# A change to a kernel

A Trainium2 kernel in raw Bass. Each change is traced through the code before it is run; then its result is given, and at the end why.

## The inputs

From the reference program:

~~~python
kernel_name = 'mk_dlrm_tower_d1_rec_r8_6693c5'
~~~

The reference program's inputs, by name, type and shape:

~~~text
r_dense_t: float32 [512, 256]
ids: int32 [512, 26]
tbl_0: float32 [12500, 64]
tbl_1: float32 [1000, 64]
tbl_2: float32 [12500, 64]
tbl_3: float32 [1000, 64]
tbl_4: float32 [1000, 64]
tbl_5: float32 [1000, 64]
tbl_6: float32 [12500, 64]
tbl_7: float32 [125000, 64]
tbl_8: float32 [1250, 64]
tbl_9: float32 [125000, 64]
tbl_10: float32 [125000, 64]
tbl_11: float32 [1250, 64]
tbl_12: float32 [12500, 64]
tbl_13: float32 [1250, 64]
tbl_14: float32 [12500, 64]
tbl_15: float32 [1000, 64]
tbl_16: float32 [1250, 64]
tbl_17: float32 [1250, 64]
tbl_18: float32 [1250, 64]
tbl_19: float32 [12500, 64]
tbl_20: float32 [1250, 64]
tbl_21: float32 [1250, 64]
tbl_22: float32 [1250, 64]
tbl_23: float32 [12500, 64]
tbl_24: float32 [12500, 64]
tbl_25: float32 [1250, 64]
W_top1: float32 [768, 512]
b_top1: float32 [512]
W_top2: float32 [512, 256]
b_top2: float32 [256]
W_top3: float32 [256, 1]
L0_rec_Wd: float32 [128, 256]
L0_rec_gd: float32 [128]
L0_rec_bd: float32 [128]
L0_rec_Ws: float32 [128, 64]
L0_rec_gs: float32 [128]
L0_rec_bs: float32 [128]
L0_rec_Wsi: float32 [32, 26]
L0_rec_gsi: float32 [32]
L0_rec_bsi: float32 [32]
L0_rec_Wl: float32 [512, 528]
L0_rec_gl: float32 [512]
L0_rec_bl: float32 [512]
~~~

## The kernel

This version passes the check below.

~~~python
from contextlib import ExitStack
import numpy as np
import concourse.bass as bass
from concourse import mybir
F32 = mybir.dt.float32
BF16 = mybir.dt.bfloat16
I32 = mybir.dt.int32
U32 = mybir.dt.uint32
ALU = mybir.AluOpType
ACT = mybir.ActivationFunctionType
AX = mybir.AxisListType
P = 128
BATCH, NT, D = 512, 26, 64
DENSE, E, PROJ = 256, 128, 32
MAXD, KEEP = 512, 384
F1, F2 = 512, 256
EPS = 1e-5
GROUPS = BATCH // P
HALF = P // 2
CHUNKS = HALF * NT // P
UNITS = 4
UB = HALF // UNITS
UNIT_CHUNKS = [range(0, 4), range(4, 7), range(7, 10), range(10, 13)]
COLS = PROJ + 2
SQ = PROJ // 8
SLOTS = PROJ // 4 + 1
LAST = SLOTS - 1
PAIR_SLOTS = [*range(SQ), LAST]
WS = len(PAIR_SLOTS)
SUMS = PROJ + COLS
NPAIR = (PROJ + 1) * PROJ // 2
PCH = 5
ZK, DK = KEEP // P, DENSE // P
MT1, MT2 = F1 // P, F2 // P
OT = MAXD // P
def a_pieces():
    out, off = [], 0
    for k in range(UNITS):
        unit = []
        for c in range(CHUNKS):
            lo = max(UB * k, (P * c) // NT)
            hi = min(UB * k + UB - 1, (P * c + P - 1) // NT)
            if lo <= hi:
                unit.append((c, lo, hi, off))
                off += hi - lo + 1
        out.append(unit)
    return out, off
PIECES, AB = a_pieces()
COL = {}
NCOL = 0
for _name, _n in (("wsT", E), ("ident", P), ("blk", P), ("eps", 1), ("gsr", E), ("gd", 1), ("bd", 1), ("gl", ZK),
                  ("bl", ZK), ("b1", MT1), ("b2", MT2), ("w3", MT2), ("grow", WS), ("gcol", WS), ("gI", PCH),
                  ("gJ", PCH), ("hI", PCH), ("hJ", PCH), ("one_row", 1), ("moved", SQ), ("own", AB),
                  ("wrow", CHUNKS * PROJ)):
    COL[_name] = (NCOL, NCOL + _n)
    NCOL += _n
def program(nc, t, out):
    ctx = ExitStack()
    with ctx:
        def sb(name, shape, dt=F32):
            return ctx.enter_context(nc.sbuf_tensor(name, shape, dt))
        def bank(name, shape):
            return ctx.enter_context(nc.psum_tensor(name, shape, F32))
        def sem(name):
            return ctx.enter_context(nc.semaphore(name))
        ids = sb("ids", [P, (GROUPS + 2) * 2 * CHUNKS], I32)
        cols = sb("cols", [P, NCOL])
        brow = sb("brow", [P, E + PROJ * NT])
        wdT = sb("wdT", [P, DK, E])
        denT = sb("denT", [P, DK, BATCH])
        w1d = sb("w1d", [P, DK, F1])
        w1z = sb("w1z", [P, ZK, F1])
        wf = sb("wf", [P, WS, MAXD])
        wlT = sb("wlT", [P, PCH, MAXD])
        ce = sb("ce", [P, 3, PCH, SUMS])
        w2 = sb("w2", [P, MT1, F2])
        loads = dict(ids=ids, cols=cols, late_cols=cols, wdT=wdT, denT=denT, w1d=w1d, w1z=w1z, wf=wf, wlT=wlT, ce=ce, w2=w2)
        early = COL["gsr"][0]
        first_loads = [("ids", [slice(None)]), ("cols", [slice(0, early)]), ("wdT", [slice(None)]), ("denT", [0, 1]),
                       ("late_cols", [slice(early, NCOL)]), ("w1d", [0, 1])]
        later_loads = [("ce", range(3)), ("wlT", range(PCH)), ("wf", range(WS)), ("w1z", range(ZK)),
                       ("w2", [slice(0, 2), slice(2, 4)])]
        BIAS_ROW = (HALF, 0)
        count = {name: 16 * len(parts) for name, parts in first_loads + later_loads}
        def of(name):
            return cols[:, COL[name][0]:COL[name][1]]
        def col(name, i=0, p0=0, p1=P):
            return cols[p0:p1, COL[name][0] + i:COL[name][0] + i + 1]
        ident = of("ident")
        base = ids[:, (GROUPS + 1) * 2 * CHUNKS:(GROUPS + 2) * 2 * CHUNKS]
        idx = sb("idx", [P, 2, 2 * CHUNKS], I32)
        mean = sb("mean", [P, 8])
        wsc = sb("wsc", [P, E])
        wse = sb("wse", [P, 2 * D])
        form = sb("form", [P, P])
        ypad = sb("ypad", [P, 2, E])
        nmean = sb("nmean", [P, CHUNKS])
        wcen = sb("wcen", [P, CHUNKS, PROJ])
        wbd = sb("wbd", [P, AB, PROJ])
        wdc = sb("wdc", [P, DK, E])
        jcol = sb("jcol", [P, PROJ])
        wsum = sb("wsum", [P, PROJ])
        wmean = sb("wmean", [P, 2])
        zeros = sb("zeros", [P, E + 512], BF16)
        xsq = sb("xsq", [P, GROUPS, E])
        xvar = sb("xvar", [P, GROUPS])
        xstd = sb("xstd", [P, GROUPS])
        xinv = sb("xinv", [P, GROUPS])
        xn = sb("xn", [P, GROUPS, E])
        xt = sb("xt", [P, BATCH])
        xone = sb("xone", [P, BATCH])
        dd = sb("dd", [P, MT1, BATCH])
        cm = sb("cm", [P, PCH, SUMS])
        cg = sb("cg", [P, 3, PCH])
        gg = sb("gg", [P, WS])
        fsum = sb("fsum", [P, WS])
        fmean = sb("fmean", [P, WS])
        emb = sb("emb", [P, CHUNKS, 2, D])
        embT = sb("embT", [P, 4, P])
        prod = sb("prod", [P, 4, P])
        var1 = sb("var1", [P, 8])
        std1 = sb("std1", [P, 8])
        inv1 = sb("inv1", [P, 8])
        embr = sb("embr", [P, CHUNKS, 2, D])
        aT = sb("aT", [P, 2, UB * PROJ])
        sq = [sb(f"sq{h}", [P, UB * PROJ]) for h in range(2)]
        var2 = [sb(f"var2{h}", [P, UB]) for h in range(2)]
        std2 = [sb(f"std2{h}", [P, UB]) for h in range(2)]
        inv2 = [sb(f"inv2{h}", [P, UB]) for h in range(2)]
        u = [[sb(f"u{k}{h}", [P, UB, COLS]) for h in range(2)] for k in range(2)]
        zt = sb("zt", [P, SLOTS, P])
        zsq = sb("zsq", [P, MAXD])
        varz = sb("varz", [P, 1])
        stdz = sb("stdz", [P, 1])
        invz = sb("invz", [P, 1])
        zn = sb("zn", [P, KEEP])
        zT = sb("zT", [P, ZK, P])
        h1s = sb("h1s", [P, MT1, P])
        h1 = sb("h1", [P, MT1, P])
        h2 = sb("h2", [P, MT2, P])
        yrow = sb("yrow", [1, BATCH])
        first_root = sb("first_root", [P, 1])
        b_tr = bank("b_tr", [P, 4, P])
        b_t = bank("b_t", [P, 4, P])
        b_a = bank("b_a", [P, 512])
        b_y = [bank(f"b_y{h}", [P, UB * PROJ]) for h in range(2)]
        b_z = bank("b_z", [P, 2, 512])
        b_f = bank("b_f", [P, OT, P])
        dd_banks = [b_y[0][:], b_y[1][:], b_z[:, 0, :], b_z[:, 1, :]]
        h1_banks = [b_tr, b_f]
        bf = b_f[:].rearrange("p a b -> p (a b)")
        loaded = {n: sem(f"loaded_{n}") for n in count}
        loaded_brow = sem("loaded_brow")
        gathered = [sem(f"gathered_{c}") for c in range(CHUNKS)]
        idx_ready = sem("idx_ready")
        chunk_free = sem("chunk_free")
        set_up = sem("set_up")
        wsc_ready = sem("wsc_ready")
        wsc_turned = sem("wsc_turned")
        wse_ready = sem("wse_ready")
        square_done = sem("square_done")
        form_ready = sem("form_ready")
        wdc_ready = sem("wdc_ready")
        dense_done = sem("dense_done")
        xvar_ready = sem("xvar_ready")
        xstd_ready = sem("xstd_ready")
        xn_ready = sem("xn_ready")
        x_turned = sem("x_turned")
        xt_ready = sem("xt_ready")
        tiles_cleared = sem("tiles_cleared")
        tiles_set = sem("tiles_set")
        xsum_done = sem("xsum_done")
        xone_ready = sem("xone_ready")
        wbd_ready = sem("wbd_ready")
        u_ones = sem("u_ones")
        cm_ready = sem("cm_ready")
        bias_ready = sem("bias_ready")
        sum_rows_done = sem("sum_rows_done")
        sum_rows_ready = sem("sum_rows_ready")
        wf_ready = sem("wf_ready")
        wf_scaled = sem("wf_scaled")
        fmean_ready = sem("fmean_ready")
        gg_ready = sem("gg_ready")
        dd_done = sem("dd_done")
        dd_ready = sem("dd_ready")
        emb_turned = sem("emb_turned")
        embT_ready = sem("embT_ready")
        form_done = sem("form_done")
        prod_ready = sem("prod_ready")
        sum1_ready = sem("sum1_ready")
        var1_ready = sem("var1_ready")
        std1_ready = sem("std1_ready")
        inv1_ready = sem("inv1_ready")
        embr_ready = sem("embr_ready")
        a_done = sem("a_done")
        aT_ready = sem("aT_ready")
        y_done = sem("y_done")
        sq_ready = sem("sq_ready")
        var2_ready = sem("var2_ready")
        std2_ready = sem("std2_ready")
        inv2_ready = sem("inv2_ready")
        u_ready = sem("u_ready")
        gram_done = sem("gram_done")
        zt_ready = sem("zt_ready")
        zt_x_ready = sem("zt_x_ready")
        pairs_done = sem("pairs_done")
        zt_seen = sem("zt_seen")
        zt_moved = sem("zt_moved")
        move_seen = sem("move_seen")
        zt_packed = sem("zt_packed")
        varz_ready = sem("varz_ready")
        stdz_ready = sem("stdz_ready")
        invz_ready = sem("invz_ready")
        zn_ready = sem("zn_ready")
        z_turned = sem("z_turned")
        zT_ready = sem("zT_ready")
        h1_summed = sem("h1_summed")
        h1_done = sem("h1_done")
        h1_ready = sem("h1_ready")
        h2_done = sem("h2_done")
        h2_ready = sem("h2_ready")
        out_done = sem("out_done")
        yrow_ready = sem("yrow_ready")
        stored = sem("stored")
        block = ctx.enter_context(nc.Block())
        def wait(eng, s, value):
            if not isinstance(value, int) or value > 0:
                eng.wait_ge(s, value)
        def upto(s, k):
            return UNITS * s + k + 1
        def walk(eng, slot, after_first=None):
            for k in range(UNITS):
                slot(0, k, True, False)
            if after_first:
                after_first()
            with eng.Fori(1, GROUPS) as s:
                for k in range(UNITS):
                    slot(s, k, True, True)
            for k in range(UNITS):
                slot(GROUPS, k, False, True)
        def earlier(s, k, back, cur, prev):
            return (s, k - back, cur) if k >= back else (s - 1, k - back + UNITS, prev)
        def gram_copy(k, h, r):
            q = 32 * (2 * (k % 2) + h)
            n = SLOTS if r < COLS - PROJ else SLOTS - 1
            b0 = HALF * h + UB * k
            src = b_z[q:q + PROJ, :, 0:8 * COLS].rearrange("p t (g c) -> p t g c", c=COLS)[:, :, :, r:r + 4 * (n - 1) + 1:4]
            dst = zt[32 * r:32 * r + PROJ, 0:n, b0:b0 + UB].rearrange("p s (t g) -> p t g s", t=2)
            return dst, src
        @block.sync
        def _(sp):
            for n, parts in first_loads:
                for part in parts:
                    src = t["cols" if n == "late_cols" else n]
                    sp.dma_start(loads[n][:, part], src[:, part]).then_inc(loaded[n], 16)
            for row in BIAS_ROW:
                sp.dma_start(brow[row:row + 1, :], t["brow"]).then_inc(loaded_brow, 16)
            later = [(n, part) for n, parts in later_loads for part in parts]
            for i, (n, part) in enumerate(later):
                if i % 2 == 0:
                    sp.wait_ge(gathered[i // 2], 32)
                sp.dma_start(loads[n][:, part], t[n][:, part]).then_inc(loaded[n], 16)
            sp.wait_ge(yrow_ready, GROUPS + 1)
            sp.dma_start(out.rearrange("b o -> o b"), yrow[0:1, :]).then_inc(stored, 16)
            sp.wait_ge(stored, 16)
        @block.gpsimd
        def _(pool):
            SPLIT = 7
            NI = 2 * CHUNKS
            for tile in (ypad[:], aT[:], zeros[:], jcol[:], zt[:, LAST, :]):
                nc.gpsimd.memset(tile, 0.0).then_inc(tiles_cleared, 1)
            pool.wait_ge(tiles_cleared, 5)
            nc.gpsimd.memset(jcol[:, 0:1], 1.0).then_inc(tiles_set, 1)
            nc.gpsimd.memset(yrow[:], 0.0).then_inc(yrow_ready, 1)
            for k in range(2):
                for h in range(2):
                    nc.gpsimd.memset(u[k][h][:, :, PROJ + 1], 1.0).then_inc(tiles_set, 1)
            pool.wait_ge(loaded["ids"], count["ids"])
            def index(s, late, count):
                lo, hi = (0, 2 * SPLIT) if not late else (2 * SPLIT, NI)
                at = bass.ds(s * NI + lo, hi - lo) if not isinstance(s, int) else slice(s * NI + lo, s * NI + hi)
                nc.gpsimd.tensor_tensor(idx[:, late, lo:hi], ids[:, at], base[:, lo:hi], ALU.add).then_inc(idx_ready, 1)
                pool.wait_ge(idx_ready, count)
            def gather(s, chunks, late):
                for c in chunks:
                    k = next(k for k in range(UNITS) if c in UNIT_CHUNKS[k])
                    if not isinstance(s, int):
                        pool.wait_ge(embr_ready, upto(s - 1, k))
                        pool.sem_inc(chunk_free, 1)
                    for h in range(2):
                        nc.gpsimd.indirect_dma_start(
                            emb[:, c, h, :], None, t["table"],
                            bass.IndirectOffsetOnAxis(ap=idx[:, late, 2 * c + h:2 * c + h + 1].bitcast(U32), axis=0),
                        ).then_inc(gathered[c], 16)
            index(0, 0, 1)
            index(0, 1, 2)
            gather(0, range(SPLIT), 0)
            gather(0, range(SPLIT, CHUNKS), 1)
            for c in range(SPLIT):
                pool.wait_ge(gathered[c], 32)
            index(1, 0, 3)
            with pool.Fori(1, GROUPS) as s:
                gather(s, range(SPLIT), 0)
                for c in range(SPLIT, CHUNKS):
                    pool.wait_ge(gathered[c], 32 * s)
                index(s, 1, 2 * s + 2)
                gather(s, range(SPLIT, CHUNKS), 1)
                for c in range(SPLIT):
                    pool.wait_ge(gathered[c], 32 * s + 32)
                index(s + 1, 0, 2 * s + 3)
        @block.tensor
        def _(pe):
            pe.wait_ge(wsc_ready, 1)
            nc.tensor.transpose(b_tr[:, 0, :], wsc[:], ident).then_inc(wsc_turned, 1)
            pe.wait_ge(wse_ready, 1)
            nc.tensor.matmul(b_t[:, 0, :], wse[:], wse[:], start=True, stop=True).then_inc(square_done, 1)
            pe.wait_ge(form_ready, 1)
            def dense_product():
                pe.wait_ge(wdc_ready, 1)
                pe.wait_ge(loaded["denT"], count["denT"])
                for g in range(GROUPS):
                    for i in range(DK):
                        mm = nc.tensor.matmul(b_f[:, g, :], denT[:, i, P * g:P * g + P], wdc[:, i, :], start=(i == 0), stop=(i == DK - 1))
                mm.then_inc(dense_done, 1)
            def first_layer_dense(blocks):
                pe.wait_ge(loaded["w1d"], count["w1d"])
                for m in blocks:
                    for i in range(DK):
                        mm = nc.tensor.matmul(dd_banks[m], w1d[:, i, P * m:P * m + P], denT[:, i, :], start=(i == 0), stop=(i == DK - 1))
                    mm.then_inc(dd_done, 1)
            def turn_x():
                pe.wait_ge(xn_ready, 1)
                for g in range(GROUPS):
                    mm = nc.tensor.transpose(b_f[:, g, :], xn[:, g, :], ident)
                mm.then_inc(x_turned, 1)
            def sum_x():
                pe.wait_ge(tiles_set, 1)
                pe.wait_ge(xt_ready, 1)
                nc.tensor.matmul(b_a[64:96, :], jcol[:], xt[:], start=True, stop=True).then_inc(xsum_done, 1)
            def sum_rows():
                pe.wait_ge(cm_ready, 1)
                pe.wait_ge(loaded["wlT"], count["wlT"])
                for c in range(PCH):
                    mm = nc.tensor.matmul(bf[0:SUMS], cm[:, c, :], wlT[:, c, :], start=(c == 0), stop=(c == PCH - 1))
                mm.then_inc(sum_rows_done, 1)
            def keep_warm(n):
                for i in range(n):
                    nc.tensor.matmul(b_t[:].rearrange("p a b -> p (a b)"), zeros[:, 0:E], zeros[:, E:], start=True, stop=True)
            def gram(s, k, h, prev):
                U = upto(s, k)
                pe.wait_ge(u_ready, 4 * U - 2 + 2 * h)
                if not prev and k == 0 and h == 0:
                    pe.wait_ge(tiles_set, 5)
                    pe.wait_ge(dd_ready, MT1)
                wait(pe, zt_ready, 2 * U - 5 + h)
                q = 32 * (2 * (k % 2) + h)
                uu = u[k % 2][h]
                for g in range(UB):
                    mm = nc.tensor.matmul(b_z[q:q + PROJ, g // 8, COLS * (g % 8):COLS * (g % 8) + COLS],
                                          uu[:, g, 0:PROJ], uu[:, g, :], start=True, stop=True)
                mm.then_inc(gram_done, 1)
            def slot(s, k, cur, prev):
                ms, mk, m_on = earlier(s, k, 1, cur, prev)
                gs_, gk, g_on = earlier(s, k, 2, cur, prev)
                if cur:
                    for i, c in enumerate(UNIT_CHUNKS[k]):
                        pe.wait_ge(gathered[c], 32 * (s + 1))
                        mm = nc.tensor.transpose(b_tr[:, i, :], emb[:, c].rearrange("p h d -> p (h d)"), ident)
                    mm.then_inc(emb_turned, 1)
                if m_on:
                    if not prev and k == 1:
                        pe.wait_ge(wbd_ready, 1)
                        pe.wait_ge(xone_ready, 1)
                    pe.wait_ge(embr_ready, upto(ms, mk))
                    for i, (c, lo, hi, off) in enumerate(PIECES[mk]):
                        nb = hi - lo + 1
                        o = (lo - UB * mk) * PROJ
                        mm = nc.tensor.matmul(b_a[:, o:o + nb * PROJ], embr[:, c].rearrange("p h d -> p (h d)"),
                                              wbd[:, off:off + nb, :].rearrange("p b q -> p (b q)"),
                                              start=(i == 0), stop=(i == len(PIECES[mk]) - 1), skip_group_check=True)
                    mm.then_inc(a_done, 1)
                if prev and k == 3:
                    pe.wait_ge(zn_ready, s)
                    for i in range(ZK):
                        mm = nc.tensor.transpose(b_f[:, i, :], zn[:, P * i:P * i + P], ident)
                    mm.then_inc(z_turned, 1)
                    if not cur:
                        keep_warm(5)
                if cur:
                    pe.wait_ge(embT_ready, upto(s, k))
                    wait(pe, prod_ready, upto(s, k) - 1)
                    for i, c in enumerate(UNIT_CHUNKS[k]):
                        mm = nc.tensor.matmul(b_t[:, i, :], embT[:, i, :], form[:], start=True, stop=True)
                    mm.then_inc(form_done, 1)
                if g_on:
                    gram(gs_, gk, 0, prev)
                if prev and k == 3:
                    pe.wait_ge(loaded["w1z"], count["w1z"])
                    pe.wait_ge(zT_ready, ZK * s)
                    for m in range(MT1):
                        for i in range(ZK):
                            mm = nc.tensor.matmul(h1_banks[m // 2][:, m, :], w1z[:, i, P * m:P * m + P], zT[:, i, :], start=(i == 0), stop=(i == ZK - 1))
                        if m % 2 == 1:
                            mm.then_inc(h1_done, 1)
                    if not cur:
                        keep_warm(5)
                if m_on:
                    if not prev and k == 1:
                        pe.wait_ge(bias_ready, 1)
                        pe.wait_ge(tiles_set, 1)
                        pe.wait_ge(dd_ready, 2)
                    wait(pe, u_ready, 4 * upto(ms, mk) - 4)
                    for h in range(2):
                        pe.wait_ge(aT_ready, 2 * upto(ms, mk) - 1 + h)
                        nc.tensor.matmul(b_y[h][:], ypad[:, h, :], aT[:, h, :], start=True, stop=True).then_inc(y_done, 1)
                if prev and k == 2:
                    pe.wait_ge(zt_packed, s)
                    pe.wait_ge(zt_x_ready, s)
                    pe.wait_ge(yrow_ready, s)
                    pe.wait_ge(wf_ready, WS)
                    for i, slot_ in enumerate(PAIR_SLOTS):
                        mm = nc.tensor.matmul(bf, zt[:, slot_, :], wf[:, i, :], start=(i == 0), stop=(i == WS - 1))
                    mm.then_inc(pairs_done, 1)
                    if not cur:
                        keep_warm(8)
                if prev and k == 3:
                    pe.wait_ge(loaded["w2"], count["w2"])
                    pe.wait_ge(h1_ready, 2 * s)
                    for m in range(MT2):
                        for i in range(MT1):
                            mm = nc.tensor.matmul(b_a[:, P * m:P * m + P], w2[:, i, P * m:P * m + P], h1[:, i, :], start=(i == 0), stop=(i == MT1 - 1))
                    mm.then_inc(h2_done, 1)
                if g_on:
                    gram(gs_, gk, 1, prev)
                if not cur and k < 2:
                    keep_warm((8, 12)[k])
                if prev and k == 3:
                    pe.wait_ge(h2_ready, s)
                    for i in range(MT2):
                        mm = nc.tensor.matmul(b_f[0:1, 0, :], col("w3", i), h2[:, i, :], start=(i == 0), stop=(i == MT2 - 1))
                    mm.then_inc(out_done, 1)
                if cur and not prev:
                    if k == 0:
                        sum_x()
                        first_layer_dense([2, 3])
                    if k == 2:
                        sum_rows()
            dense_product()
            first_layer_dense([0, 1])
            turn_x()
            walk(pe, slot)
        @block.scalar
        def _(act):
            act.wait_ge(loaded["cols"], count["cols"])
            nc.scalar.activation(first_root[:], col("eps"), ACT.Sqrt)
            act.wait_ge(wsc_turned, 1)
            nc.scalar.copy(wse[:], b_tr[:, 0, :]).then_inc(wse_ready, 1)
            def x_std():
                act.wait_ge(dense_done, 1)
                for g in range(GROUPS):
                    nc.scalar.activation(xsq[:, g, :], b_f[:, g, :], ACT.Square, accum_out=xvar[:, g:g + 1]).then_inc(xvar_ready, 1)
                act.wait_ge(xvar_ready, GROUPS)
                nc.scalar.activation(xstd[:], xvar[:], ACT.Sqrt, scale=1.0 / E, bias=col("eps")).then_inc(xstd_ready, 1)
            def first_layer_dense(blocks):
                act.wait_ge(loaded["late_cols"], count["late_cols"])
                for m in blocks:
                    act.wait_ge(dd_done, m + 1)
                    nc.scalar.activation(dd[:, m, :], dd_banks[m], ACT.Identity, bias=col("b1", m)).then_inc(dd_ready, 1)
            def x_columns():
                act.wait_ge(x_turned, 1)
                nc.scalar.activation(xt[:], bf, ACT.Identity, scale=col("gd"), bias=col("bd")).then_inc(xt_ready, 1)
            def pair_rows_scale(slots):
                act.wait_ge(loaded["wf"], count["wf"])
                act.wait_ge(gg_ready, 1)
                for i in slots:
                    nc.scalar.activation(wf[:, i, :], wf[:, i, :], ACT.Identity, scale=gg[:, i:i + 1],
                                         accum_out=fsum[:, i:i + 1]).then_inc(wf_scaled, 1)
            def pair_rows_centre(slots):
                act.wait_ge(fmean_ready, 1)
                for i in slots:
                    nc.scalar.activation(wf[:, i, :], wf[:, i, :], ACT.Identity, bias=fmean[:, i:i + 1]).then_inc(wf_ready, 1)
            def copy_gram(s, k, h):
                act.wait_ge(gram_done, 2 * upto(s, k) - 1 + h)
                if k == 0 and h == 0 and (not isinstance(s, int) or s > 0):
                    act.wait_ge(pairs_done, s)
                for r in range(4):
                    ins = nc.scalar.copy(*gram_copy(k, h, r))
                ins.then_inc(zt_ready, 1)
            def second_root(s, k, h):
                act.wait_ge(var2_ready, 2 * upto(s, k) - 1 + h)
                nc.scalar.activation(std2[h][:], var2[h][:], ACT.Sqrt, scale=1.0 / PROJ, bias=col("eps")).then_inc(std2_ready, 1)
            def slot(s, k, cur, prev):
                ms, mk, m_on = earlier(s, k, 1, cur, prev)
                gs_, gk, g_on = earlier(s, k, 2, cur, prev)
                hs, hk, h_on = earlier(s, k, 3, cur, prev)
                if cur:
                    n = len(UNIT_CHUNKS[k])
                    act.wait_ge(emb_turned, upto(s, k))
                    nc.scalar.copy(embT[:, 0:n, :], b_tr[:, 0:n, :]).then_inc(embT_ready, 1)
                if g_on and k != 3:
                    second_root(gs_, gk, 1)
                if m_on:
                    act.wait_ge(a_done, upto(ms, mk))
                    if not prev and k == 1:
                        act.wait_ge(tiles_set, 1)
                    for h in range(2):
                        p = slice(HALF * h, HALF * h + HALF)
                        nc.scalar.copy(aT[p, h, :], b_a[p, :]).then_inc(aT_ready, 1)
                if prev and k == 3:
                    act.wait_ge(z_turned, s)
                    for i in range(ZK):
                        nc.scalar.activation(zT[:, i, :], b_f[:, i, :], ACT.Identity, scale=col("gl", i), bias=col("bl", i)).then_inc(zT_ready, 1)
                if h_on and hk == 0:
                    copy_gram(hs, hk, 0)
                    at = slice(P * hs, P * hs + P) if isinstance(hs, int) else bass.ds(P * hs, P)
                    if not prev:
                        act.wait_ge(tiles_set, 1)
                        act.wait_ge(xone_ready, 1)
                    nc.scalar.copy(zt[64:96, LAST, :], xone[64:96, at]).then_inc(zt_x_ready, 1)
                if h_on:
                    copy_gram(hs, hk, 1)
                if g_on and gk > 0:
                    copy_gram(gs_, gk, 0)
                if cur:
                    n = 2 * len(UNIT_CHUNKS[k])
                    act.wait_ge(var1_ready, upto(s, k))
                    nc.scalar.activation(std1[:, 0:n], var1[:, 0:n], ACT.Sqrt).then_inc(std1_ready, 1)
                if prev and k == 3:
                    for m in (0, 2):
                        act.wait_ge(h1_summed, 2 * s - 1 + m // 2)
                        nc.scalar.activation(h1[:, m:m + 2, :], h1s[:, m:m + 2, :], ACT.Relu).then_inc(h1_ready, 1)
                if m_on:
                    for h in range(2):
                        act.wait_ge(y_done, 2 * upto(ms, mk) - 1 + h)
                        nc.scalar.activation(sq[h][:], b_y[h][:], ACT.Square).then_inc(sq_ready, 1)
                    second_root(ms, mk, 0)
                    if k == 2:
                        second_root(ms, mk, 1)
                if prev and k == 2:
                    act.wait_ge(pairs_done, s)
                    nc.scalar.activation(zsq[:], bf, ACT.Square, accum_out=varz[:]).then_inc(varz_ready, 1)
                    act.wait_ge(varz_ready, s)
                    nc.scalar.activation(stdz[:], varz[:], ACT.Sqrt, scale=1.0 / MAXD, bias=col("eps")).then_inc(stdz_ready, 1)
                if prev and k == 3:
                    act.wait_ge(h2_done, s)
                    for m in range(MT2):
                        ins = nc.scalar.activation(h2[:, m, :], b_a[:, P * m:P * m + P], ACT.Relu, bias=col("b2", m))
                    ins.then_inc(h2_ready, 1)
                if cur and not prev:
                    if k == 0:
                        first_layer_dense([2, 3])
                    if k == 2:
                        pair_rows_scale(range(SQ))
                    if k == 3:
                        pair_rows_centre(range(SQ))
            x_std()
            first_layer_dense([0, 1])
            x_columns()
            walk(act, slot)
        @block.vector
        def _(dve):
            step = [0]
            def done(ins):
                step[0] += 1
                ins.then_inc(set_up, 1)
                dve.wait_ge(set_up, step[0])
            def ready(ins, s):
                ins.then_inc(s, 1)
                dve.wait_ge(s, 1)
            v = nc.vector
            dve.wait_ge(loaded["cols"], count["cols"])
            done(v.tensor_reduce(mean[:, 0:1], of("wsT"), AX.X, ALU.add))
            done(v.tensor_scalar(mean[:, 1:2], mean[:, 0:1], -1.0 / E, None, ALU.mult))
            ready(v.tensor_scalar(wsc[:], of("wsT"), mean[:, 1:2], None, ALU.add), wsc_ready)
            dve.wait_ge(loaded["wdT"], count["wdT"])
            done(v.tensor_reduce(mean[:, 2:4], wdT[:], AX.X, ALU.add))
            done(v.tensor_scalar(mean[:, 4:6], mean[:, 2:4], -1.0 / E, None, ALU.mult))
            for i in range(DK):
                ins = v.tensor_scalar(wdc[:, i, :], wdT[:, i, :], mean[:, 4 + i:5 + i], None, ALU.add)
            ready(ins, wdc_ready)
            dve.wait_ge(square_done, 1)
            ready(v.scalar_tensor_tensor(out=form[:], in0=b_t[:, 0, :], scalar=1.0 / E, in1=of("blk"), op0=ALU.mult, op1=ALU.mult), form_ready)
            dve.wait_ge(loaded["late_cols"], count["late_cols"])
            wrow = of("wrow").rearrange("p (c q) -> p c q", q=PROJ)
            done(v.tensor_reduce(nmean[:], wrow, AX.X, ALU.add))
            done(v.tensor_scalar(nmean[:], nmean[:], -1.0 / PROJ, None, ALU.mult))
            done(v.tensor_tensor(wcen[:], wrow, nmean[:].unsqueeze(2).broadcast_to([P, CHUNKS, PROJ]), ALU.add))
            for unit in PIECES:
                for c, lo, hi, off in unit:
                    nb = hi - lo + 1
                    ins = v.tensor_tensor(wbd[:, off:off + nb, :], wcen[:, c:c + 1, :].broadcast_to([P, nb, PROJ]),
                                          cols[:, COL["own"][0] + off:COL["own"][0] + off + nb].unsqueeze(2).broadcast_to([P, nb, PROJ]), ALU.mult)
            ready(ins, wbd_ready)
            def projection_weights():
                dve.wait_ge(tiles_set, 1)
                gsr = COL["gsr"]
                for h in range(2):
                    p = slice(64 * h, 64 * h + 64)
                    ins = v.tensor_tensor(ypad[p, h, :], wsc[p, :], cols[p, gsr[0]:gsr[1]], ALU.mult)
                dve.wait_ge(loaded_brow, 32)
                rows = [slice(r, r + 1) for r in BIAS_ROW]
                for h, r in enumerate(rows):
                    v.tensor_copy(ypad[r, h, :], brow[r, 0:E])
                    ins = v.tensor_reduce(wsum[r, :], brow[r, E:].rearrange("p (q n) -> p q n", n=NT), AX.X, ALU.add)
                done(ins)
                for r in rows:
                    ins = v.tensor_reduce(wmean[r, 0:1], wsum[r, :], AX.X, ALU.add)
                done(ins)
                for r in rows:
                    ins = v.tensor_scalar(wmean[r, 1:2], wmean[r, 0:1], -1.0 / PROJ, None, ALU.mult)
                done(ins)
                for h, r in enumerate(rows):
                    ins = v.tensor_scalar(aT[r, h, :].rearrange("p (b q) -> p b q", q=PROJ), wsum[r, :].unsqueeze(1).broadcast_to([1, UB, PROJ]),
                                          wmean[r, 1:2], None, ALU.add)
                ready(ins, bias_ready)
            def x_scale():
                dve.wait_ge(xstd_ready, 1)
                done(v.reciprocal(xinv[:], xstd[:]))
                v.tensor_tensor(xn[:], b_f[:], xinv[:].unsqueeze(2).broadcast_to([P, GROUPS, E]), ALU.mult).then_inc(xn_ready, 1)
            def x_rows():
                dve.wait_ge(xsum_done, 1)
                ready(v.tensor_scalar(xone[64:96, :], b_a[64:96, :], col("one_row", 0, 64, 96), None, ALU.add), xone_ready)
            def sum_coefficients():
                ready(v.tensor_tensor(gg[:], of("gcol"), of("grow"), ALU.mult), gg_ready)
                dve.wait_ge(loaded["ce"], count["ce"])
                v.tensor_tensor(cg[:, 0, :], of("gI"), of("hJ"), ALU.mult)
                v.tensor_tensor(cg[:, 1, :], of("gJ"), of("hI"), ALU.mult)
                done(v.tensor_tensor(cg[:, 2, :], of("hI"), of("hJ"), ALU.mult))
                for c in range(PCH):
                    ins = v.tensor_scalar(cm[:, c, :], ce[:, 0, c, :], cg[:, 0, c:c + 1], None, ALU.mult)
                done(ins)
                for j in (1, 2):
                    for c in range(PCH):
                        ins = v.scalar_tensor_tensor(out=cm[:, c, :], in0=ce[:, j, c, :], scalar=cg[:, j, c:c + 1], in1=cm[:, c, :],
                                                     op0=ALU.mult, op1=ALU.add)
                    if j == 1:
                        done(ins)
                ready(ins, cm_ready)
            def pair_means():
                dve.wait_ge(wf_scaled, SQ)
                v.tensor_scalar(fmean[:, 0:SQ], fsum[:, 0:SQ], -1.0 / MAXD, None, ALU.mult).then_inc(fmean_ready, 1)
            def last_pair_rows():
                r, L = slice(0, SUMS), slice(WS - 1, WS)
                dve.wait_ge(sum_rows_done, 1)
                done(v.scalar_tensor_tensor(out=wf[r, WS - 1, :], in0=wf[r, WS - 1, :], scalar=gg[r, L], in1=bf[r], op0=ALU.mult, op1=ALU.add))
                done(v.tensor_reduce(fsum[:, L], wf[:, WS - 1, :], AX.X, ALU.add))
                done(v.tensor_scalar(fmean[:, L], fsum[:, L], -1.0 / MAXD, None, ALU.mult))
                v.tensor_scalar(wf[:, WS - 1, :], wf[:, WS - 1, :], fmean[:, L], None, ALU.add).then_inc(wf_ready, 1)
            def slot(s, k, cur, prev):
                ms, mk, m_on = earlier(s, k, 1, cur, prev)
                gs_, gk, g_on = earlier(s, k, 2, cur, prev)
                if prev and k == 2:
                    dve.wait_ge(zt_ready, 2 * UNITS * s)
                    dve.sem_inc(zt_seen, 1)
                    v.stream_shuffle(zt[:, SQ:2 * SQ, :], zt[:, SQ:2 * SQ, :], [16 + i % 16 for i in range(32)]).then_inc(zt_moved, 1)
                    dve.wait_ge(zt_moved, s)
                    dve.sem_inc(move_seen, 1)
                    v.copy_predicated(zt[:, 0:SQ, :], of("moved").bitcast(U32).unsqueeze(2).broadcast_to([P, SQ, P]),
                                      zt[:, SQ:2 * SQ, :]).then_inc(zt_packed, 1)
                if cur and not prev and k == 3:
                    pair_means()
                if cur:
                    c0, n = UNIT_CHUNKS[k][0], len(UNIT_CHUNKS[k])
                    U = upto(s, k)
                    src = emb[:, c0:c0 + n]
                    dve.wait_ge(form_done, U)
                    v.tensor_tensor(prod[:, 0:n, :], b_t[:, 0:n, :], src.rearrange("p c h d -> p c (h d)"), ALU.mult).then_inc(prod_ready, 1)
                    dve.wait_ge(prod_ready, U)
                    v.tensor_reduce(var1[:, 0:2 * n], prod[:, 0:n, :].rearrange("p c (h d) -> p (c h) d", h=2), AX.X, ALU.add).then_inc(sum1_ready, 1)
                    dve.wait_ge(sum1_ready, U)
                    v.tensor_scalar(var1[:, 0:2 * n], var1[:, 0:2 * n], 0.0, EPS, ALU.max, ALU.add).then_inc(var1_ready, 1)
                    dve.wait_ge(std1_ready, U)
                    v.reciprocal(inv1[:, 0:2 * n], std1[:, 0:2 * n]).then_inc(inv1_ready, 1)
                    dve.wait_ge(inv1_ready, U)
                    v.tensor_tensor(embr[:, c0:c0 + n].rearrange("p c h d -> p (c h) d"), src.rearrange("p c h d -> p (c h) d"),
                                    inv1[:, 0:2 * n].unsqueeze(2).broadcast_to([P, 2 * n, D]), ALU.mult).then_inc(embr_ready, 1)
                if prev and k == 3:
                    at = slice(P * (s - 1), P * s) if isinstance(s, int) else bass.ds(P * (s - 1), P)
                    for m in (0, 2):
                        dve.wait_ge(h1_done, 2 * s - 1 + m // 2)
                        v.tensor_tensor(h1s[:, m:m + 2, :], h1_banks[m // 2][:, m:m + 2, :], dd[:, m:m + 2, at], ALU.add).then_inc(h1_summed, 1)
                if m_on:
                    if not prev and k == 1:
                        dve.wait_ge(xt_ready, 1)
                    for h in range(2):
                        N = 2 * upto(ms, mk) - 1 + h
                        dve.wait_ge(sq_ready, N)
                        v.tensor_reduce(var2[h][:], sq[h][:].rearrange("p (b q) -> p b q", q=PROJ), AX.X, ALU.add).then_inc(var2_ready, 1)
                    for h in range(2):
                        N = 2 * upto(ms, mk) - 1 + h
                        uu = u[mk % 2][h]
                        dve.wait_ge(std2_ready, N)
                        v.reciprocal(inv2[h][:], std2[h][:]).then_inc(inv2_ready, 1)
                        b0 = P * ms + HALF * h + UB * mk
                        at = slice(b0, b0 + UB) if isinstance(ms, int) else bass.ds(b0, UB)
                        v.tensor_copy(uu[:, :, PROJ], xt[:, at]).then_inc(u_ready, 1)
                        dve.wait_ge(inv2_ready, N)
                        v.tensor_tensor(uu[:, :, 0:PROJ], b_y[h][:].rearrange("p (b q) -> p b q", q=PROJ),
                                        inv2[h][:].unsqueeze(2).broadcast_to([P, UB, PROJ]), ALU.mult).then_inc(u_ready, 1)
                if prev and k == 2:
                    dve.wait_ge(stdz_ready, s)
                    v.reciprocal(invz[:], stdz[:]).then_inc(invz_ready, 1)
                    dve.wait_ge(invz_ready, s)
                    v.tensor_scalar(zn[:], bf[:, 0:KEEP], invz[:], None, ALU.mult).then_inc(zn_ready, 1)
                if prev and k == 3:
                    dve.wait_ge(out_done, s)
                    at = slice(P * (s - 1), P * s) if isinstance(s, int) else bass.ds(P * (s - 1), P)
                    v.tensor_copy(yrow[0:1, at], b_f[0:1, 0, :]).then_inc(yrow_ready, 1)
                if cur and not prev:
                    if k == 0:
                        x_rows()
                    if k == 1:
                        sum_coefficients()
                    if k == 3:
                        last_pair_rows()
            x_scale()
            projection_weights()
            walk(dve, slot)
def shape_constants():
    rows = [12500, 1000, 12500, 1000, 1000, 1000, 12500, 125000, 1250, 125000, 125000, 1250, 12500, 1250, 12500, 1000,
            1250, 1250, 1250, 12500, 1250, 1250, 1250, 12500, 12500, 1250]
    first = np.concatenate([[0], np.cumsum(rows)[:-1]]).astype(np.int32)
    f = np.arange(CHUNKS * P)
    row_b, row_n = (f // NT).reshape(CHUNKS, P), (f % NT).reshape(CHUNKS, P)
    return first, row_b, row_n
def lay_out(inputs):
    g = {k: np.asarray(v) for k, v in inputs.items()}
    first, row_b, row_n = shape_constants()
    a = {}
    a["table"] = np.concatenate([g[f"tbl_{i}"] for i in range(NT)], axis=0)
    ids = g["ids"].reshape(GROUPS, 2, HALF, NT)
    joined = ids[:, :, row_b, row_n].transpose(3, 0, 2, 1).reshape(P, -1)
    base = np.repeat(first[row_n].T[:, :, None], 2, axis=2).reshape(P, -1)
    a["ids"] = np.ascontiguousarray(np.concatenate([joined, np.zeros_like(base), base], axis=1))
    wsi = g["L0_rec_Wsi"]
    a["wdT"] = np.ascontiguousarray(g["L0_rec_Wd"].T.reshape(DK, P, E).transpose(1, 0, 2))
    a["denT"] = np.ascontiguousarray(g["r_dense_t"].T.reshape(DK, P, BATCH).transpose(1, 0, 2))
    wl, gsi, bsi = g["L0_rec_Wl"], g["L0_rec_gsi"], g["L0_rec_bsi"]
    ti, tj = np.tril_indices(PROJ + 1, k=-1)
    pair = {(int(i), int(j)): n for n, (i, j) in enumerate(zip(ti, tj))}
    wf = np.zeros((4, PROJ, WS, MAXD), np.float32)
    grow, gcol = np.ones((2, 4, PROJ, WS), np.float32)
    moved = np.zeros((4, PROJ, SQ), np.float32)
    M = PROJ // 2
    for c in range(M):
        s, r = c // 4, c % 4
        for p in range(PROJ):
            i, j = (M + c, M + p) if p < c else (p, c)
            moved[r, p, s] = p < c
            grow[r, p, s], gcol[r, p, s] = gsi[i], gsi[j]
            if i > j:
                wf[r, p, s] = wl[:, pair[i + 1, j + 1]]
    for p in range(PROJ):
        wf[0, p, WS - 1] = wl[:, pair[p + 1, 0]]
        grow[0, p, WS - 1] = gsi[p]
    a["wf"] = wf.reshape(P, WS, MAXD)
    wlT = np.zeros((PCH * P, MAXD), np.float32)
    wlT[:NPAIR] = wl.T
    a["wlT"] = np.ascontiguousarray(wlT.reshape(PCH, P, MAXD).transpose(1, 0, 2))
    ce = np.zeros((3, PCH * P, P), np.float32)
    n = np.arange(NPAIR)
    real = tj > 0
    ce[0, n[real], 32 + ti[real] - 1] = 1.0
    ce[1, n[real], 32 + tj[real] - 1] = 1.0
    ce[1, n[~real], 64] = 1.0
    ce[2, n[real], 65] = E
    a["ce"] = np.ascontiguousarray(ce.reshape(3, PCH, P, P).transpose(2, 0, 1, 3)[:, :, :, :SUMS])
    w1 = np.concatenate([g["W_top1"][:KEEP], g["W_top1"][MAXD:]], axis=0)
    w1 = w1.reshape(ZK + DK, P, F1).transpose(1, 0, 2)
    a["w1z"], a["w1d"] = np.ascontiguousarray(w1[:, :ZK]), np.ascontiguousarray(w1[:, ZK:])
    a["w2"] = np.ascontiguousarray(g["W_top2"].reshape(MT1, P, F2).transpose(1, 0, 2))
    cols = np.zeros((P, NCOL), np.float32)
    def put(name, values):
        cols[:, COL[name][0]:COL[name][1]] = values
    put("wsT", np.concatenate([g["L0_rec_Ws"].T] * 2, axis=0))
    put("ident", np.eye(P))
    put("blk", np.kron(np.eye(2), np.ones((D, D))))
    put("gsr", g["L0_rec_gs"])
    put("wrow", wsi.T[row_n].transpose(1, 0, 2).reshape(P, -1))
    own = np.zeros((P, AB), np.float32)
    for unit in PIECES:
        for c, lo, hi, off in unit:
            own[:, off:off + hi - lo + 1] = row_b[c][:, None] == np.arange(lo, hi + 1)
    put("own", own)
    put("gd", g["L0_rec_gd"].reshape(P, 1))
    put("bd", g["L0_rec_bd"].reshape(P, 1))
    put("gl", g["L0_rec_gl"][:KEEP].reshape(ZK, P).T)
    put("bl", g["L0_rec_bl"][:KEEP].reshape(ZK, P).T)
    put("b1", g["b_top1"].reshape(MT1, P).T)
    put("b2", g["b_top2"].reshape(MT2, P).T)
    put("w3", g["W_top3"].reshape(MT2, P).T)
    put("grow", grow.reshape(P, WS))
    put("gcol", gcol.reshape(P, WS))
    put("moved", moved.reshape(P, SQ))
    def pairs(values, x_value):
        full = np.zeros(PCH * P, np.float32)
        full[:NPAIR] = values
        full[:NPAIR][x_value[0]] = x_value[1]
        return full.reshape(PCH, P).T
    never = np.zeros(NPAIR, bool)
    put("gI", pairs(gsi[ti - 1], (never, 0.0)))
    put("hI", pairs(bsi[ti - 1], (never, 0.0)))
    put("gJ", pairs(gsi[np.maximum(tj, 1) - 1], (~real, 1.0)))
    put("hJ", pairs(bsi[np.maximum(tj, 1) - 1], (~real, 0.0)))
    put("eps", EPS)
    cols[65, COL["one_row"][0]] = 1.0
    a["cols"] = cols
    a["brow"] = np.concatenate([g["L0_rec_bs"], wsi.reshape(-1)])[None, :]
    return a
def kernel(**inputs):
    import concourse.bacc as _bacc
    from concourse.bass_utils import run_bass_kernel_spmd as _run
    arrays = lay_out(inputs)
    nc = _bacc.Bacc("TRN2", target_bir_lowering=False, num_devices=1)
    t = {n: nc.dram_tensor("in_" + n, v.shape, mybir.dt.from_np(v.dtype), kind="ExternalInput").ap() for n, v in arrays.items()}
    out = nc.dram_tensor("out", (BATCH, 1), F32, kind="ExternalOutput").ap()
    program(nc, t, out)
    r = _run(nc, [{"in_" + n: v for n, v in arrays.items()}], core_ids=[0])
    return r.results[0]["out"]
~~~

## The check

Each version is built for the chip and then run in the instruction-level simulator with its race detector on. The run must end, and the outputs must be finite and agree with the reference within bounds. A version can fail by a data race, a semaphore race, a deadlock, NaN or inf, wrong values, a read of memory that it has not written, or a refusal by the build. The simulator fills memory that was never written with NaN and refuses most reads of bytes that still belong to an earlier tile. The race detector takes semaphore waits and drains, with what follows from them, as order. Queue order serves between TensorE's matmuls and transposes, except in the row-tile case below; on another engine it does not order a compute instruction's write after an earlier compute instruction's read, whatever the distance. It also counts as data races, when nothing orders them, two engines on one PSUM bank and 32-partition quadrant, reads included; two matmuls from different row tiles of one tiling mode into one bank and quadrant; and two Pool instructions in which different Q7 cores both read or both write the same 16 partitions, the cores being counted from each operand's start partition. A wait on an engine's compute instruction covers its earlier compute instructions. Most reads of SBUF or PSUM bytes last written under another tensor's name are refused, padding included.

## Change 1, to the kernel above

~~~diff
--- before.py
+++ after.py
@@ -112,6 +112,7 @@
         dd = sb("dd", [P, MT1, BATCH])
         cm = sb("cm", [P, PCH, SUMS])
         cg = sb("cg", [P, 3, PCH])
+        term = sb("term", [P, 2, PCH, SUMS - 1])
         gg = sb("gg", [P, WS])
         fsum = sb("fsum", [P, WS])
         fmean = sb("fmean", [P, WS])
@@ -178,7 +179,6 @@
         sum_rows_done = sem("sum_rows_done")
         sum_rows_ready = sem("sum_rows_ready")
         wf_ready = sem("wf_ready")
-        wf_scaled = sem("wf_scaled")
         fmean_ready = sem("fmean_ready")
         gg_ready = sem("gg_ready")
         dd_done = sem("dd_done")
@@ -338,7 +338,7 @@
                 pe.wait_ge(xt_ready, 1)
                 nc.tensor.matmul(b_a[64:96, :], jcol[:], xt[:], start=True, stop=True).then_inc(xsum_done, 1)
             def sum_rows():
-                pe.wait_ge(cm_ready, 1)
+                pe.wait_ge(cm_ready, 2)
                 pe.wait_ge(loaded["wlT"], count["wlT"])
                 for c in range(PCH):
                     mm = nc.tensor.matmul(bf[0:SUMS], cm[:, c, :], wlT[:, c, :], start=(c == 0), stop=(c == PCH - 1))
@@ -409,9 +409,10 @@
                         pe.wait_ge(bias_ready, 1)
                         pe.wait_ge(tiles_set, 1)
                         pe.wait_ge(dd_ready, 2)
-                    wait(pe, u_ready, 4 * upto(ms, mk) - 4)
                     for h in range(2):
                         pe.wait_ge(aT_ready, 2 * upto(ms, mk) - 1 + h)
+                        if prev or k > 1:
+                            pe.wait_ge(u_ready, 4 * upto(ms, mk) - 6 + 2 * h)
                         nc.tensor.matmul(b_y[h][:], ypad[:, h, :], aT[:, h, :], start=True, stop=True).then_inc(y_done, 1)
                 if prev and k == 2:
                     pe.wait_ge(zt_packed, s)
@@ -469,16 +470,12 @@
             def x_columns():
                 act.wait_ge(x_turned, 1)
                 nc.scalar.activation(xt[:], bf, ACT.Identity, scale=col("gd"), bias=col("bd")).then_inc(xt_ready, 1)
-            def pair_rows_scale(slots):
+            def pair_rows():
                 act.wait_ge(loaded["wf"], count["wf"])
-                act.wait_ge(gg_ready, 1)
-                for i in slots:
+                act.wait_ge(fmean_ready, 1)
+                for i in range(SQ):
                     nc.scalar.activation(wf[:, i, :], wf[:, i, :], ACT.Identity, scale=gg[:, i:i + 1],
-                                         accum_out=fsum[:, i:i + 1]).then_inc(wf_scaled, 1)
-            def pair_rows_centre(slots):
-                act.wait_ge(fmean_ready, 1)
-                for i in slots:
-                    nc.scalar.activation(wf[:, i, :], wf[:, i, :], ACT.Identity, bias=fmean[:, i:i + 1]).then_inc(wf_ready, 1)
+                                         bias=fmean[:, i:i + 1]).then_inc(wf_ready, 1)
             def copy_gram(s, k, h):
                 act.wait_ge(gram_done, 2 * upto(s, k) - 1 + h)
                 if k == 0 and h == 0 and (not isinstance(s, int) or s > 0):
@@ -499,6 +496,10 @@
                     nc.scalar.copy(embT[:, 0:n, :], b_tr[:, 0:n, :]).then_inc(embT_ready, 1)
                 if g_on and k != 3:
                     second_root(gs_, gk, 1)
+                if prev and k == 3:
+                    act.wait_ge(z_turned, s)
+                    for i in range(ZK):
+                        nc.scalar.activation(zT[:, i, :], b_f[:, i, :], ACT.Identity, scale=col("gl", i), bias=col("bl", i)).then_inc(zT_ready, 1)
                 if m_on:
                     act.wait_ge(a_done, upto(ms, mk))
                     if not prev and k == 1:
@@ -506,10 +507,6 @@
                     for h in range(2):
                         p = slice(HALF * h, HALF * h + HALF)
                         nc.scalar.copy(aT[p, h, :], b_a[p, :]).then_inc(aT_ready, 1)
-                if prev and k == 3:
-                    act.wait_ge(z_turned, s)
-                    for i in range(ZK):
-                        nc.scalar.activation(zT[:, i, :], b_f[:, i, :], ACT.Identity, scale=col("gl", i), bias=col("bl", i)).then_inc(zT_ready, 1)
                 if h_on and hk == 0:
                     copy_gram(hs, hk, 0)
                     at = slice(P * hs, P * hs + P) if isinstance(hs, int) else bass.ds(P * hs, P)
@@ -519,7 +516,9 @@
                     nc.scalar.copy(zt[64:96, LAST, :], xone[64:96, at]).then_inc(zt_x_ready, 1)
                 if h_on:
                     copy_gram(hs, hk, 1)
-                if g_on and gk > 0:
+                if cur and not prev and k == 2:
+                    pair_rows()
+                if g_on and k in (0, 1):
                     copy_gram(gs_, gk, 0)
                 if cur:
                     n = 2 * len(UNIT_CHUNKS[k])
@@ -529,6 +528,8 @@
                     for m in (0, 2):
                         act.wait_ge(h1_summed, 2 * s - 1 + m // 2)
                         nc.scalar.activation(h1[:, m:m + 2, :], h1s[:, m:m + 2, :], ACT.Relu).then_inc(h1_ready, 1)
+                if g_on and k == 3:
+                    copy_gram(gs_, gk, 0)
                 if m_on:
                     for h in range(2):
                         act.wait_ge(y_done, 2 * upto(ms, mk) - 1 + h)
@@ -549,10 +550,6 @@
                 if cur and not prev:
                     if k == 0:
                         first_layer_dense([2, 3])
-                    if k == 2:
-                        pair_rows_scale(range(SQ))
-                    if k == 3:
-                        pair_rows_centre(range(SQ))
             x_std()
             first_layer_dense([0, 1])
             x_columns()
@@ -626,19 +623,17 @@
                 v.tensor_tensor(cg[:, 0, :], of("gI"), of("hJ"), ALU.mult)
                 v.tensor_tensor(cg[:, 1, :], of("gJ"), of("hI"), ALU.mult)
                 done(v.tensor_tensor(cg[:, 2, :], of("hI"), of("hJ"), ALU.mult))
-                for c in range(PCH):
-                    ins = v.tensor_scalar(cm[:, c, :], ce[:, 0, c, :], cg[:, 0, c:c + 1], None, ALU.mult)
+                wide = [P, PCH, SUMS - 1]
+                for j in range(2):
+                    ins = v.tensor_tensor(term[:, j], ce[:, j, :, 0:SUMS - 1], cg[:, j, :].unsqueeze(2).broadcast_to(wide), ALU.mult)
+                v.tensor_tensor(cm[:, :, SUMS - 1], ce[:, 2, :, SUMS - 1], cg[:, 2, :], ALU.mult).then_inc(cm_ready, 1)
                 done(ins)
-                for j in (1, 2):
-                    for c in range(PCH):
-                        ins = v.scalar_tensor_tensor(out=cm[:, c, :], in0=ce[:, j, c, :], scalar=cg[:, j, c:c + 1], in1=cm[:, c, :],
-                                                     op0=ALU.mult, op1=ALU.add)
-                    if j == 1:
-                        done(ins)
-                ready(ins, cm_ready)
+                v.tensor_tensor(cm[:, :, 0:SUMS - 1], term[:, 0], term[:, 1], ALU.add).then_inc(cm_ready, 1)
             def pair_means():
-                dve.wait_ge(wf_scaled, SQ)
-                v.tensor_scalar(fmean[:, 0:SQ], fsum[:, 0:SQ], -1.0 / MAXD, None, ALU.mult).then_inc(fmean_ready, 1)
+                dve.wait_ge(loaded["wf"], count["wf"])
+                done(v.tensor_reduce(fsum[:, 0:SQ], wf[:, 0:SQ, :], AX.X, ALU.add))
+                v.scalar_tensor_tensor(out=fmean[:, 0:SQ], in0=fsum[:, 0:SQ], scalar=-1.0 / MAXD, in1=gg[:, 0:SQ],
+                                       op0=ALU.mult, op1=ALU.mult).then_inc(fmean_ready, 1)
             def last_pair_rows():
                 r, L = slice(0, SUMS), slice(WS - 1, WS)
                 dve.wait_ge(sum_rows_done, 1)
@@ -657,8 +652,6 @@
                     dve.sem_inc(move_seen, 1)
                     v.copy_predicated(zt[:, 0:SQ, :], of("moved").bitcast(U32).unsqueeze(2).broadcast_to([P, SQ, P]),
                                       zt[:, SQ:2 * SQ, :]).then_inc(zt_packed, 1)
-                if cur and not prev and k == 3:
-                    pair_means()
                 if cur:
                     c0, n = UNIT_CHUNKS[k][0], len(UNIT_CHUNKS[k])
                     U = upto(s, k)
@@ -709,9 +702,10 @@
                 if cur and not prev:
                     if k == 0:
                         x_rows()
+                        sum_coefficients()
                     if k == 1:
-                        sum_coefficients()
-                    if k == 3:
+                        pair_means()
+                    if k == 2:
                         last_pair_rows()
             x_scale()
             projection_weights()
~~~

### Trace

**Step 1. Hunks, in order.**
- Adds SBUF `term` [P, 2, 5, 65], fp32.
- Drops `wf_scaled`.
- PE `sum_rows`: `cm_ready` 1 becomes 2.
- PE y matmuls: `u_ready` wait `4U-4` becomes per half, `4U-6+2h`, after the `aT_ready` wait, skipped for the first unit.
- ACT: two passes over `wf[:, 0:4]` merge into `pair_rows`, which waits `loaded["wf"]` and `fmean_ready`.
- ACT slot: `zT` copies move ahead of the `aT` copies.
- ACT slot: `pair_rows` runs in slot 2. `copy_gram(gs_, gk, 0)` stays for k in (0, 1) and moves after the h1 Relu for k = 3.
- ACT tail calls removed.
- DVE `sum_coefficients`: wide ops through `term`. `pair_means`: reduce of raw `wf`, then product with `gg`.
- DVE `slot`: pair_means leaves slot 3; sum_coefficients goes to slot 0, pair_means to slot 1, last_pair_rows to slot 2.

**Step 2. Space.** `term` adds 2·5·65·4 = 2600 bytes per partition. NCOL is 1056 and AB is 64 + 12 = 76. Summing all tiles of the old version gives about 34741 words, 138964 bytes; with `term` it is about 141.6 KB. The Trainium skill's SBUF page gives about 208 KiB usable, so there is room.

**Step 3. y matmul guard.** Each unit increments `u_ready` four times: h0 x column, h0 product, h1 x column, h1 product. Unit U-1 starts at 4(U-2), so its h0 product, which reads `b_y[0]`, is count 4U-6, and its h1 product, which reads `b_y[1]`, is 4U-4. The new waits are exactly those. U = 2: 2 and 4. Inside the loop, s = 1, k = 0: U = 4, waits 10 and 12. Last, s = 4, k = 0: U = 16, waits 58 and 60. The first unit (k = 1, not prev) has no earlier reader but the dd copies, held by `pe.wait_ge(dd_ready, 2)`. ACT also reads `b_y[h]` for the Square; the DVE product waits `inv2_ready`, behind `std2_ready`, `var2_ready` and `sq_ready`, so it is covered. While PE writes `b_y[0]`, DVE may read `b_y[1]`, which is another bank.

**Step 4. Did the old stronger wait guard anything else?** `sq[0]` is rewritten after ACT's `second_root(ms, mk, 0)` waited `var2_ready` of the previous unit. `sq[1]` is rewritten after `second_root(..., 1)`, at the start of slots 0, 1 and 2, or at the end of slot 2 in place of slot 3. `std2[h]` is rewritten after `var2_ready` of unit U, a DVE instruction issued after unit U-1's reciprocals, and a wait covers earlier ones. `u[k%2][h]` of unit U follows `y_done` of U, which lies behind both grams of unit U-2 on PE. Nothing else hung on it.

**Step 5. `sum_coefficients` values.** SUMS = 66. `ce[0]` is nonzero only in columns 32 to 63, `ce[1]` in 32 to 64, `ce[2]` in 65 only. Column 65 is therefore `ce2·cg2`, and columns 0 to 64 are `ce0·cg0 + ce1·cg1`. This equals the old three-term sum. Shapes: `cg[:, j, :]` [P,5] broadcasts to [P,5,65], and `cm[:, :, 65]` is [P,5] on both inputs. All inputs start at partition 0 in SBUF.

**Step 6. Order inside it.** `ins` is the second `term` product; `done(ins)` is written after the column-65 product, so the `set_up` increment sits on `term[:, 1]`. Is the sum safe? The `dve.wait_ge(set_up, ...)` stands before the add, and the wait on `term[:, 1]` covers `term[:, 0]`. `cg` is closed by the preceding `done`. `cm_ready` reaches 2 only after the final add, and both increments are DVE's, so PE sees all of `cm`. The column-65 write and the add touch disjoint bytes. `step[0]` advances only in the unrolled slots, so the counts stay aligned.

**Step 7. Loads for the earlier positions.** DVE slot 0 waits `ce` = 48. SP issues those after `gathered[0]` and `gathered[1]` reach 32. DVE slot 1 waits `wf` = 80; the five `wf` loads are items 8 to 12, behind `gathered[4]` to `gathered[6]`. Pool issues the gathers of all thirteen chunks of group 0 with no wait on DVE, so no cycle arises. `late_cols` was waited before.

**Step 8. `pair_means` and `pair_rows`.** The mean of gg·wf over 512 columns is gg·mean(wf), since `gg` is one value per partition and slot. `fmean = fsum·(-1/512)·gg`, then `gg·wf + fmean`: the same result as the two passes. `fsum` is closed by `done`, and `gg` by `ready(..., gg_ready)` in slot 0. ACT overwrites `wf[:, 0:4]` after `fmean_ready`, whose instruction follows the DVE reduce that reads them; the same wait covers the `gg` write, so losing the ACT `gg_ready` wait is harmless. `wf_ready`: 4 from ACT plus 1 from `last_pair_rows` gives WS = 5, as PE waits.

**Step 9. Deadlock through `fmean_ready`.** ACT slot 2 blocks on it before `std1`. DVE issues it at the end of slot 1, after unit 0's products, which need `std2_ready` 2. That second root is ACT's `second_root(gs_, gk, 1)` at the start of slot 2, ahead of `pair_rows`. The `embT` copy before it needs PE's slot 2 transposes, and PE's slot 1 needs only `aT_ready`, `bias_ready` and the like. The `aT` copies need `a_done`, behind `embr_ready` of unit 1, which DVE gives in slot 1 before unit 0's products. The chain runs forward.

**Step 10. `last_pair_rows` in slot 2.** It waits `sum_rows_done`, at the end of PE slot 2. PE there needs y of unit 1 (`u_ready` 2 and 4) and gram of unit 0 (`u_ready` 2 and 4), all earlier in DVE's stream. `b_f` was last read by ACT for `xt`, closed by `xt_ready` in `sum_x`; DVE then reads it after the matmuls, and the next writer waits `wf_ready`. It touches column 4 of `fsum`, `fmean` and `wf`, disjoint from ACT's 0 to 3. `wf`'s load was waited in slot 1.

**Step 11. `zT` ahead of `aT`.** PE slot 3 order is emb transposes, a, z transposes, form. ACT's order is now embT, zT, aT. `z_turned` needs `zn_ready`, from slot 2, and nothing of this slot's `aT`. The h2 matmuls write `b_a` after `h1_ready`, and those Relus still follow the `aT` copies that read it. `h1_banks[1]` is `b_f`, written after `zT_ready`.

**Step 12. Moved gram copy.** Order of increments: slot 3 gives (0,0), (0,1), (1,0); slot 0 (1,1), (2,0); slot 1 (2,1), (3,0); slot 2 (3,1). Unchanged. Unit 1 h0 reads quadrant 64; its next writer is gram of unit 3, waiting `2·4-5 = 3`, the third copy. Before the copy ACT waits `h1_summed`, which needs h1 matmuls, issued after gram(1,0) and before anything that needs this copy. The h2 wait on `h1_ready` precedes gram(1,1), and the Relus now precede the copy, so no cycle forms.

**Step 13. Weighing.** No fault was found. The riskiest new access is the y matmul into `b_y[0]` while DVE still works on the other half; `pe.wait_ge(u_ready, 4 * upto(ms, mk) - 6 + 2 * h)` closes it. Small doubt remains on attaching `set_up` to an instruction after a later one was written. The forecast is a pass.

Verdict before the run: it passes the check (chance of passing: 90 in 100).

### Result

The version passed the check.

## Why change 1 passed

A near version deadlocked:

~~~text
DeadlockException: Deadlock detected!
simulate(): machine quiescent with 29 timeline(s) still parked — deadlock:
  core 0 I-1140: parked on SemWait { wait: SyncWait { sync_type: semaphore, id: 151, ant_name: Some("fmean_ready"), wait_mode: sem_ge_imm, wait_value: Some(1), wait_reg: None }, receive_overhead_ns: 8 }
  core 0 I-1535: parked on SemWait { wait: SyncWait { sync_type: semaphore, id: 169, ant_name: Some("std2_ready"), wait_mode: sem_ge_imm, wait_value: Some(2), wait_reg: None }, receive_overhead_ns: 7 }
[cut]
~~~

From that version to this one:

~~~diff
--- before.py
+++ after.py
@@ -517,4 +517,6 @@
                 if h_on:
                     copy_gram(hs, hk, 1)
+                if cur and not prev and k == 2:
+                    pair_rows()
                 if g_on and k in (0, 1):
                     copy_gram(gs_, gk, 0)
@@ -549,6 +551,4 @@
                     if k == 0:
                         first_layer_dense([2, 3])
-                    if k == 1:
-                        pair_rows()
             x_std()
             first_layer_dense([0, 1])
~~~

The place most easily broken is where ACT waits `fmean_ready`. DVE gives that increment in `pair_means()`, called at the tail of its slot 1. Earlier in the same slot DVE must pass `dve.wait_ge(std2_ready, N)` with N = 1 and then 2.

ACT's slot 1 issues only `second_root(ms, mk, 0)`; the h = 1 root comes at the start of slot 2, from `if g_on and k != 3: second_root(gs_, gk, 1)`. In this version `pair_rows()` stands in slot 2 behind that root, so `std2_ready` reaches 2, DVE finishes unit 0 and runs `pair_means()`, and ACT's wait is met. The `aT` copies of slot 2 also precede it.

The near version called `pair_rows()` at the tail of ACT slot 1. ACT then waited for `fmean_ready` 1 before issuing the root that DVE needed. The message counts 29 parked timelines, and the two it prints before the cut are these waits: `fmean_ready` at 1 and `std2_ready` at 2. That one belongs to ACT and the other to DVE follows from the code. The rule comes from the code and the message: each engine's stream stops at an unmet wait, so an increment placed behind it cannot arrive.

The other risks close too: per-half `u_ready` counts 4U-6 and 4U-4 follow the product reading each `b_y` bank, and `wf_ready` still reaches 5.

On a chip. No chip run of this version is shown, and a pass in the simulator leaves that open.

The trace in hindsight. The forecast was right. Step 9 decided it: it put the second root "at the start of slot 2, ahead of `pair_rows`", which is the exact cycle the near version closed. Step 13 names another access as riskiest, though step 9 held the narrower margin. Step 6 is false in "`step[0]` advances only in the unrolled slots": `done` is also called 11 times outside the slots, 7 in the setup, 1 in `x_scale` and 3 in `projection_weights`. It is never called inside the `Fori` body, so the conclusion stands. The recounted sums (34741 words, 141564 bytes with `term`) hold. The pass settles, for the simulator, step 13's doubt about `done(ins)` adding `set_up` to an instruction after a later one was written. No step rested on left-out lines.

To carry over. When a wait on another engine's result is moved to a different slot of a software pipeline, list what that engine must first receive, and check that each such increment is issued ahead of the moved wait.
